# A change to a kernel

A Trainium2 kernel in raw Bass. Each change is traced through the code before it is run; then its result is given, and at the end why.

## The inputs

From the reference program:

~~~python
kernel_name = 'mk_perceiver_d2_seqx_r4_64f019'
~~~

The reference program's inputs, by name, type and shape:

~~~text
x: float32 [16, 64, 256]
ctx_1024: float32 [16, 256, 256]
mask_BxS2_ik0: int32 [16, 256]
L0_xattn_ln_l_w: float32 [256]
L0_xattn_ln_l_b: float32 [256]
L0_xattn_ln_c_w: float32 [256]
L0_xattn_ln_c_b: float32 [256]
L0_xattn_Wq: float32 [256, 1024]
L0_xattn_Wkv: float32 [256, 2048]
L0_xattn_Wo: float32 [1024, 256]
L0_xattn_bo: float32 [256]
L0_attn_wq: float32 [256, 64]
L0_attn_bq: float32 [64]
L0_attn_wqc: float32 [64, 128]
L0_attn_bqc: float32 [128]
L0_attn_wqr: float32 [256, 128]
L0_attn_bqr: float32 [128]
L0_attn_wkv: float32 [256, 64]
L0_attn_bkv: float32 [64]
L0_attn_wkr: float32 [256, 128]
L0_attn_bkr: float32 [128]
L0_attn_wkc: float32 [64, 128]
L0_attn_bkc: float32 [128]
L0_attn_wv: float32 [64, 256]
L0_attn_bv: float32 [256]
L0_attn_wo: float32 [256, 256]
L0_attn_bo: float32 [256]
L0_ffn_ln1_g: float32 [256]
L0_ffn_ln1_b: float32 [256]
L0_ffn_ln2_g: float32 [256]
L0_ffn_ln2_b: float32 [256]
L0_ffn_Wq: float32 [256, 256]
L0_ffn_Wk: float32 [256, 256]
L0_ffn_Wv: float32 [256, 256]
L0_ffn_Wo: float32 [256, 256]
L0_ffn_Wg: float32 [256, 8]
L0_ffn_W1: float32 [8, 256, 1024]
L0_ffn_b1: float32 [8, 1024]
L0_ffn_W2: float32 [8, 1024, 256]
L0_ffn_b2: float32 [8, 256]
L1_xattn_Wq: float32 [256, 256]
L1_xattn_bq: float32 [256]
L1_xattn_Wk: float32 [256, 256]
L1_xattn_bk: float32 [256]
L1_xattn_Wv: float32 [256, 256]
L1_xattn_bv: float32 [256]
L1_xattn_Wo: float32 [256, 256]
L1_xattn_bo: float32 [256]
L1_attn_W_Q: float32 [256, 256]
L1_attn_W_K: float32 [256, 256]
L1_attn_W_V: float32 [256, 256]
L1_attn_W_O: float32 [256, 256]
L1_ffn_k0: bool [512, 1024]
L1_ffn_k1: bool [1024, 1024]
L1_ffn_k2: bool [1024, 256]
L1_ffn_s0: float32 []
L1_ffn_s1: float32 []
L1_ffn_s2: float32 []
~~~

## The kernel

This version passes the check below. Parts that the changes do not touch are left out, as marked.

~~~python
from contextlib import ExitStack
import numpy as np
import concourse.bass as bass
from concourse import mybir
F32 = mybir.dt.float32
F32R = mybir.dt.float32r
BF16 = mybir.dt.bfloat16
U8 = mybir.dt.uint8
U32 = mybir.dt.uint32
I32 = mybir.dt.int32
ALU = mybir.AluOpType
ACT = mybir.ActivationFunctionType
AX_X = mybir.AxisListType.X
P = 128
B, N, D, S = 16, 64, 256, 256
T = B * N // P
KD = D // P
H = 16
INNER = 1024
VW = 66
XVW = 18
E, F = 8, 1024
# ... lines 23 to 32 left out
COLS = {}
# ... lines 34 to 38 left out
def build(nc, a, out):
    with ExitStack() as ctx:
        at = [(nc.sbuf_base + 31) // 32 * 32]
        def sb(name, shape, dt=F32):
            size = int(np.prod(shape[1:])) * (1 if dt == U8 else 2 if dt == BF16 else 4)
            here = at[0]
            at[0] += (size + 31) // 32 * 32
            assert at[0] <= nc.sbuf_usable_end, (name, at[0])
            return nc.alloc_sbuf_tensor_at(name, shape, dt, offset=here)
        def sem(name):
            return ctx.enter_context(nc.semaphore(name))
        ps = ctx.enter_context(nc.psum_tensor("ps", [P, 8, 512], F32))
# ... lines 51 to 54 left out
        ident = cst[:, C_IDENT:C_IDENT + P]
        identb = sb("identb", [P, P], BF16)
        causalb = sb("causalb", [P, N], BF16)
# ... lines 58 to 65 stand in the diff
        maskT = sb("maskT", [P, B, 2])
        maskTi = sb("maskTi", [P, B, 2], I32)
        padneg = sb("padneg", [P, B, S], BF16)
        head_of = cst[:, C_HEAD:C_HEAD + 8]
        par_of = cst[:, C_PAR:C_PAR + 2]
        w_sq_at = at[0]
# ... lines 72 to 89 left out
        def vec(name, i=0):
            at0, _ = COLS[name]
            return col[:, at0 + i:at0 + i + 1]
        gw = sb("gw", [P, T, 4])
        tri = nc.alloc_sbuf_tensor_at("tri", [P, P], BF16, offset=at[0])
# ... lines 95 to 119 left out
        before = sb("before", [P, P], BF16)
# ... lines 121 to 124 left out
        class X0:
# ... lines 126 to 128 left out
            latT = sb("x0latT", [P, KD, P])
# ... lines 130 to 136 left out
            pT = sb("x0pT", [P, 8, 512])
# ... lines 138 to 140 left out
            attT = sb("x0attT", [P, 8, P])
# ... lines 142 to 148 left out
        at[0] = mark
        h = sb("h", [P, D])
        h1_at = at[0]
        class SB:
            hT = sb("sa_hT", [P, KD, P])
            cqkvT = sb("cqkvT", [P, P])
            rope = sb("rope", [P, 4, P])
            qbd = [sb(f"sa_qbd{i}", [P, KD, 2, 2, N]) for i in range(3)]
# ... lines 157 to 164 stand in the diff
            attT = sb("sa_attT", [P, KD, P])
# ... lines 166 to 172 stand in the diff
        yg_at = mark1 + 4 * KD * F
        ew1 = [sb(f"ew{i}_1", [P, KD, F]) for i in range(NW)]
        ew2_at = at[0]
        ew2 = [sb(f"ew{i}_2", [P, FT, D]) for i in range(NW2)]
        ew2_lo = [nc.alloc_sbuf_tensor_at(f"ew{i}_2lo", [P, FT, D], F32R, offset=ew2_at + 4 * FT * D * i) for i in range(NW2)]
# ... lines 178 to 191 left out
        end_moe, at[0] = at[0], h1_at
# ... lines 193 to 196 left out
        at[0] = w_mla_at
# ... lines 198 to 200 left out
        at[0] = w_sq_at + 8 * D
# ... lines 202 to 204 left out
        at[0] = end_moe
        maskrow = nc.alloc_sbuf_tensor_at("maskrow", [P, B // 2, S], I32, offset=u_at)
        at[0] = mark1
# ... lines 208 to 211 left out
        class X1:
            cin = nc.alloc_sbuf_tensor_at("x1cin", [P, 2, 4, D], F32, offset=u_at)
            cT_hi, cT_lo = (nc.alloc_sbuf_tensor_at("x1cT_" + n, [P, KD, 512], F32R, offset=mark1 + o) for n, o in (("hi", 0), ("lo", 4 * D * 4)))
            w_hi, w_lo = (nc.alloc_sbuf_tensor_at("x1w_" + n, [P, KD, 2, D], F32R, offset=mark1 + 12 * KD * F + o) for n, o in (("hi", 0), ("lo", 4 * D * 4)))
            latT = sb("x1latT", [P, KD, P])
            qbd = [sb(f"x1qbd{i}", [P, KD, 2, 2, N]) for i in range(2)]
            kT = [sb(f"x1kT{i}", [P, KD, 512]) for i in range(2)]
            v = [sb(f"x1v{i}", [P, 4, H, XVW]) for i in range(2)]
            max = sb("x1max", [P, 2, 4, 2])
            neg = [sb(f"x1neg{i}", [P, 4, 32], BF16) for i in range(2)]
            negT = [sb(f"x1negT{i}", [P, P], BF16) for i in range(2)]
            rinv = sb("x1rinv", [P, H])
            att = sb("x1att", [P, D])
            attT = sb("x1attT", [P, KD, P])
            pT = sb("x1pT", [P, 2, 2, 4, 2, P])
        at[0] = mark2
# ... lines 228 to 235 left out
        ld = {k: sem("ld_" + k) for k in ("x", "rest", "const", "x0q", "x0k", "x0v", "x0o", "mla", "sq0", "sq1", "xw", "pad", "wg", "b2", "zero")}
# ... lines 237 to 278 left out
        LEAD = 5
        ITEMS = [("mla", _t) for _t in range(LEAD)]
# ... lines 281 to 294 left out
        ROWS = {(k, _t): n * T + _t for k, n in (("mla", 0), ("mlp", 5)) for _t in range(T)}
# ... lines 296 to 302 left out
        for _n in range(-2, 2 * T + 2):
# ... lines 304 to 313 left out
        def row_rstd(pool, t, s, phase, idx):
            var, one, tmp = rn_cur[:, s, 1:2], bass.ds(t, 1), rn_tmp[:, s, :]
# ... lines 316 to 331 left out
        def row_apply(dve, t, src, dsts, phase):
            idx, one = ROWS[phase, t], bass.ds(t, 1)
# ... lines 334 to 337 left out
        class Ring:
# ... lines 339 to 346 left out
            def bank(self, t, k):
                return self.banks[self.at[t, k] % len(self.banks)]
            def wait_emptied(self, eng, t, k):
                eng.wait_ge(*self.emptied[self.at[t, k]])
            def wait_filled(self, eng, t, k):
                eng.wait_ge(self.fill, self.at[t, k] + 1)
            def wait_free(self, pe, t, k):
                n = self.at[t, k] - len(self.banks)
                if n >= 0:
                    pe.wait_ge(*self.emptied[n])
        class SA:
            fill = sem("sa_fill")
            by_act = sem("sa_by_act")
            by_dve = sem("sa_by_dve")
            tri = sem("sa_tri")
            tables = sem("sa_tables")
            ready = sem("sa_ready")
            frame = sem("sa_frame")
            v_frame = sem("sa_v_frame")
            roped0 = sem("sa_roped0")
            roped = sem("sa_roped")
# ... lines 368 to 377 stand in the diff
        class C0:
            fill, by_act, by_dve = SA.fill, SA.by_act, SA.by_dve
            A_hi = sem("c0_A_hi")
            w_hi = sem("c0_w_hi")
            w_lo = sem("c0_w_lo")
# ... lines 383 to 386 left out
            exp = sem("c0_exp")
            clip = sem("c0_clip")
            pv = sem("c0_pv")
# ... lines 390 to 393 left out
        FILLS = [(("x0", 0), k) for k in ("cT0", "cT1", "K0", "K1", "lat", "K2", "K3", "q0", "q1", "A00", "A01", "A10", "A11", "v0", "v1", "A20", "A21", "A30", "A31")]
# ... lines 395 to 415 left out
        for _lo, _hi in SPANS:
            if _lo:
                FILLS += X1_FILLS
            for _n in range(_lo, _hi + (1 if _lo else 4)):
                def _at(m, *kinds):
                    return [(m, k) for k in kinds if _lo <= m < _hi]
                def _routed(m, k):
# ... lines 423 to 429 stand in the diff
                    else:
                        f = 3 * (_n - _hi + 2)
                        FILLS += _ff("h", f, f + 1) + _at(_n - 1, "pv") + _ff("h", *range(f + 2, min(f + 3, FT))) + _ff("T", 4, 5) * (_n == _hi) + _at(_n - 1, "T", "y")
                    continue
                FILLS += _at(_n + 2, *(("lat", "rope", "qkc") if is_mla(_n + 2) else ("k", "q") if not _lo or _n > _lo else ())) + _at(_n - 1, "pv")
                _early = mla_pair(_n + 2)
                FILLS += _routed(_n - 3, "router") + _at(_n + 2, "v") + _at(_n + 3, "hT") * _early + _at(_n - 1, "T", "y")
# ... lines 437 to 440 left out
        RS = Ring([ps[:, i, :] for i in range(4)], FILLS, ("cT1", "q1", "K1", "K3", "v1", "v3", "v5", "v7", "T1", "rope", "k", "pv", "y", "y2", "router", "rank"),
                  SA.fill, SA.by_act, SA.by_dve, _more)
        QS = ps[:, 4:8, :]
# ... lines 444 to 446 left out
        def wait_emptied(eng, t, k):
            RS.wait_emptied(eng, ("x0", t), k)
        def wait_filled(eng, t, k):
            RS.wait_filled(eng, ("x0", t), k)
        def wait_bank(pe, t, k):
            RS.wait_free(pe, ("x0", t), k)
        S_BANK, PV_BANK = (4, 5), 6
        def pe_x0(pe):
# ... lines 455 to 511 left out
            def fill_v(t, i):
                tok, half = i // 2, i % 2
# ... lines 514 to 572 left out
            def fill_y_half(t, what):
                half = ("y", "y2").index(what)
# ... lines 575 to 623 left out
        def act_x0(act):
# ... lines 625 to 649 left out
            def exp(t, u):
                act.wait_ge(C0.scores, 8 * t + u + 1)
                nc.scalar.activation(g.pT[:, u, :], ps[:, S_BANK[u % 2], :], ACT.Exp, scale=64.0 ** -0.5).then_inc(C0.exp, 1)
            def attT(t):
# ... lines 654 to 694 left out
        def self_tables(dve):
            nc.vector.tensor_copy(identb[:, :], ident).then_inc(setup, 1)
            nc.vector.tensor_copy(causalb[:, :], cst[:, C_CAUSAL:C_CAUSAL + N]).then_inc(setup, 1)
            nc.vector.tensor_reduce(row_is[:, :], ident.rearrange("p (r c) -> p c r", c=32)[:, 0:8, :], AX_X, ALU.add).then_inc(setup, 1)
            dve.wait_ge(setup, 3)
            nc.vector.tensor_copy(one_row[:, :], row_is[:, 0:1].broadcast_to((P, P)))
            for i in range(2):
                nc.vector.tensor_tensor(pick_row[:, i, :], row_is[:, i:i + 1].broadcast_to((P, P)), row_is[:, 2 + i:3 + i].broadcast_to((P, P)), ALU.add)
            for b in range(2):
                half = slice(64 * b, 64 * b + 64)
                nc.vector.memset(frame[half, (1 - b) * XVW:(1 - b) * XVW + XVW], 0.0)
                nc.vector.memset(frame[half, b * XVW:b * XVW + 16], 0.0)
                last = nc.vector.memset(frame[half, b * XVW + 16:b * XVW + XVW], 1.0)
# ... lines 708 to 720 stand in the diff
                xt = x[:, t, :]
                srcs = [g.cin[:, t % 2, k, :] for k in range(4)] + [xt]
# ... lines 723 to 726 left out
                elif part == 1:
# ... lines 728 to 736 left out
            def cT(t):
                wait_filled(dve, t, "cT1")
                nc.vector.tensor_scalar(g.cT[:, 1, :], bank_of(t, "cT1"), vec("ln_c_w", 1), vec("ln_c_b", 1), ALU.mult, ALU.add).then_inc(C0.by_dve, 1)
            def cT_split(t):
# ... lines 741 to 744 left out
                nc.vector.tensor_tensor(g.cT_lo[t % 2][:, :, :], g.cT[:, :, :], g.cT_hi[t % 2][:, :, :].bitcast(F32), ALU.subtract).then_inc(C0.cT_lo, 1)
# ... lines 746 to 761 left out
            def attend(t, pg):
                n = 2 * t + pg
                dve.wait_ge(C0.pv, n + 1)
                pv = ps[:, PV_BANK:PV_BANK + 2, 0:4 * VW].rearrange("p a (j d) -> p a j d", j=4)
# ... lines 766 to 769 left out
            def attT(t):
# ... lines 771 to 866 left out
        class C1:
            fill, by_act, by_dve = SA.fill, SA.by_act, SA.by_dve
            w_hi = sem("c1_w_hi")
            w_lo = sem("c1_w_lo")
# ... lines 871 to 874 left out
            neg_hi = sem("c1_neg_hi")
            neg = sem("c1_neg")
            e_ps = sem("c1_e_ps")
            exp = sem("c1_exp")
# ... lines 879 to 881 left out
        class R1:
            def bank(t, k):
                return RS.bank(("x1", t), k)
            def wait_emptied(eng, t, k):
                RS.wait_emptied(eng, ("x1", t), k)
            def wait_filled(eng, t, k):
                RS.wait_filled(eng, ("x1", t), k)
            def wait_free(pe, t, k):
                RS.wait_free(pe, ("x1", t), k)
        Q1 = ps[:, 4:8, :]
        def pe_x1(pe):
            g = X1
            def fill_cT(t, i):
# ... lines 895 to 899 left out
                last.then_inc(C1.fill, 1)
            def fill_lat(t):
                pe.wait_ge(rn_done, ROW_BASE["x1"] + t + 1)
                R1.wait_free(pe, t, "lat")
                for i in range(KD):
                    last = nc.tensor.transpose(R1.bank(t, "lat")[:, i * P:i * P + P], h[:, i * P:i * P + P], ident)
                last.then_inc(C1.fill, 1)
            def fill_q(t):
                R1.wait_emptied(pe, t, "lat")
# ... lines 909 to 915 stand in the diff
                if i == 0:
                    if t == 0:
                        pe.wait_ge(C1.w_lo, 1)
# ... lines 919 to 926 left out
                last.then_inc(C1.fill, 1)
            def fill_v(t, i):
# ... lines 929 to 935 left out
                last.then_inc(C1.fill, 1)
            def quad_free(t, b, of_exp):
                if of_exp:
                    pe.wait_ge(C1.max, 2 * t + 2) if b == 0 else pe.wait_ge(C1.exp, 4 * t + 2)
# ... lines 940 to 960 left out
            def fill_neg(t, b):
                pe.wait_ge(C1.neg, 2 * t + b + 1)
                R1.wait_free(pe, t, f"neg{b}")
                nc.tensor.transpose(R1.bank(t, f"neg{b}")[:, 0:N].bitcast(BF16), g.neg[b][:, :, :].rearrange("p r c -> p (r c)"), identb[:, :]).then_inc(C1.fill, 1)
            def exponents(t, b):
                R1.wait_emptied(pe, t, f"neg{b}")
                quad_free(t, b, True)
                for kt in range(2):
                    keys = slice(b * S + kt * P, b * S + kt * P + P)
                    for hf in range(2):
                        at0 = (2 * kt + hf) * P
                        for r in range(4):
                            nc.tensor.matmul(Q1[:, r, at0:at0 + P], pick_row[32 * r:32 * r + 32, hf, :], g.negT[b][32 * r:32 * r + 32, :],
                                             start=True, stop=False, skip_group_check=True)
                        for r in range(4):
                            last = nc.tensor.matmul(Q1[:, r, at0:at0 + P], g.kT[t % 2][32 * r:32 * r + 32, hf, keys],
                                                    g.qbd[t % 2][32 * r:32 * r + 32, hf, b, :, :].rearrange("p a n -> p (a n)"),
                                                    start=False, stop=True, skip_group_check=True)
                last.then_inc(C1.e_ps, 1)
            def fill_pv(t, half):
                if half == 0:
                    pe.wait_ge(C1.exp, 4 * t + 4)
                    if t == 0:
                        pe.wait_ge(C1.ones, 1)
                    R1.wait_emptied(pe, t, "v0")
                    R1.wait_emptied(pe, t, "v1")
                    R1.wait_free(pe, t, "pv")
                for hd in range(8 * half, 8 * half + 8):
                    hf, r, par = hd // 8, hd // 2 % 4, hd % 2
                    for kt in range(2):
                        for b in range(2):
                            last = nc.tensor.matmul(R1.bank(t, "pv")[64 * b:64 * b + 64, hd * XVW:hd * XVW + XVW],
                                                    g.pT[:, b, kt, r, hf, par * N:par * N + N], g.v[t % 2][:, 2 * b + kt, hd, :],
                                                    start=(kt == 0), stop=(kt == 1), skip_group_check=True)
                if half == 1:
                    last.then_inc(C1.fill, 1)
            def fill_T(t):
                R1.wait_emptied(pe, t, "pv")
                R1.wait_free(pe, t, "T")
                for i in range(KD):
                    last = nc.tensor.transpose(R1.bank(t, "T")[:, i * P:i * P + P], g.att[:, i * P:i * P + P], ident)
                last.then_inc(C1.fill, 1)
            def fill_y(t):
# ... lines 1004 to 1010 stand in the diff
                fill_k(0, 1)
                fill_v(0, 0)
# ... lines 1013 to 1041 left out
        def act_x1(act):
# ... lines 1043 to 1057 left out
            def neg(t, b):
                R1.wait_filled(act, t, f"neg{b}")
                nc.scalar.activation(g.negT[b][:, :], R1.bank(t, f"neg{b}")[:, 0:N].bitcast(BF16), ACT.Copy).then_inc(C1.by_act, 1)
            def exps(t, b):
                act.wait_ge(C1.e_ps, 2 * t + b + 1)
                if t > 0:
                    R1.wait_filled(act, t - 1, "pv")
                for kt in range(2):
                    nc.scalar.activation(g.pT[:, b, kt, :, :, :].rearrange("p r f n -> p r (f n)"), Q1[:, :, kt * S:kt * S + S], ACT.Exp,
                                         bias=maskT[:, 2 * t + b, kt:kt + 1], scale=0.25).then_inc(C1.exp, 1)
            def attT(t):
# ... lines 1069 to 1090 left out
        def dve_x1(dve):
# ... lines 1092 to 1124 left out
            def attend(t):
# ... lines 1126 to 1128 left out
                pv = R1.bank(t, "pv")[:, 0:H * XVW].rearrange("p (h d) -> p h d", h=H)
# ... lines 1130 to 1195 left out
        def pe_self(pe, span, last):
# ... lines 1197 to 1212 left out
            def fill_rope(n):
# ... lines 1214 to 1218 left out
                last.then_inc(SA.fill, 1)
            def fill_qkc(n):
# ... lines 1221 to 1224 left out
                last.then_inc(SA.fill, 1)
            def fill_qk(n, what):
# ... lines 1227 to 1233 left out
                last.then_inc(SA.fill, 1)
            def fill_v(n):
                RS.wait_free(pe, n, "v")
                if ITEMS[n][0] == "mla":
                    last = nc.tensor.matmul(RS.bank(n, "v")[:, 0:D], g.cqkvT[:, :], w_mlac[:, 2 * P:2 * P + D], start=True, stop=True)
                else:
                    for k in range(KD):
                        last = nc.tensor.matmul(RS.bank(n, "v")[:, 0:D], g.hT[:, k, :], square(n)[:, k, 2, :], start=(k == 0), stop=(k == 1))
                last.then_inc(SA.fill, 1)
# ... lines 1243 to 1251 stand in the diff
                    pe.wait_ge(C0.exp, 8 * T)
                    pe.wait_ge(C0.att, 2 * T)
                if mla:
                    pe.wait_ge(SA.rope, ITEMS[n][1] + 1)
# ... lines 1256 to 1258 left out
                causal = ITEMS[n][0] != "ffn"
                if causal:
                    for r in range(4):
                        nc.tensor.matmul(QS[:, r, 0:D], identb[:, :], causalb[:, :].rearrange("p (o n) -> p o n", o=1).broadcast_to((P, 4, N)),
# ... lines 1263 to 1312 stand in the diff
                for k in range(KD):
                    last = nc.tensor.transpose(RS.bank(n, "T")[:, k * P:k * P + P], g.att[:, k * P:k * P + P], ident)
                last.then_inc(SA.fill, 1)
            def fill_y(n):
# ... lines 1317 to 1321 left out
                last.then_inc(SA.fill, 1)
            def fill_mT(n):
# ... lines 1324 to 1327 left out
                last.then_inc(SA.fill, 1)
            def fill_router(n):
# ... lines 1330 to 1333 left out
                last.then_inc(SA.fill, 1)
# ... lines 1335 to 1378 left out
            else:
# ... lines 1380 to 1402 left out
                RS.wait_free(pe, ("x1", t), "pv")
                keep_clock(RS.bank(("x1", t), "pv"), 3)
# ... lines 1405 to 1407 left out
                x1_T(t)
                fill_qk(lo + 2, "q")
# ... lines 1410 to 1434 stand in the diff
                            ff_rows(pe, 4)
# ... lines 1436 to 1442 stand in the diff
                        ff_rows(pe, 3)
                    continue
                if is_mla(n + 2):
                    fill_lat(n + 2)
                    if n == lo + 1:
                        fill_rope(n + 2)
                    if ahead:
# ... lines 1450 to 1475 stand in the diff
                if final == 1:
                    place(3)
                if final == 2:
                    place(5)
                if front:
# ... lines 1481 to 1487 left out
                if final == 0:
                    place(0)
# ... lines 1490 to 1496 stand in the diff
                    fill_hT(n + 3)
                if routed(span, n - 2):
# ... lines 1499 to 1509 left out
        def act_self(act, span, last):
# ... lines 1511 to 1521 left out
            def lat(n):
                RS.wait_filled(act, n, "lat")
                nc.scalar.activation(g.cqkvT[:, :], RS.bank(n, "lat")[:, 0:P], ACT.Gelu, bias=vec("bqkv")).then_inc(SA.by_act, 1)
            def qkc(n):
# ... lines 1526 to 1530 left out
                nc.scalar.activation(g.kT[n % 3][:, 0, :], bank[:, P:2 * P], ACT.Gelu, bias=vec("bkc")).then_inc(SA.by_act, 1)
            def rope(n):
                act.wait_ge(SA.roped, ITEMS[n][1] + 1)
                for par in range(2):
                    nc.scalar.activation(g.qbd[n % 3][:, 1, :, par, :], g.rope[:, 0, :].rearrange("p (b n) -> p b n", b=2), ACT.Gelu, scale=par_of[:, par:par + 1])
                nc.scalar.activation(g.kT[n % 3][:, 1, :], g.rope[:, 2, :], ACT.Gelu).then_inc(SA.rope, 1)
            def q(n):
                RS.wait_filled(act, n, "q")
                for par in range(2):
                    last = nc.scalar.activation(g.qbd[n % 3][:, :, :, par, :], RS.bank(n, "q")[:, 0:D].rearrange("p (k b n) -> p k b n", k=2, b=2), ACT.Copy,
                                                scale=par_of[:, par:par + 1])
                last.then_inc(SA.by_act, 1)
            def v(n):
                RS.wait_filled(act, n, "v")
                act.wait_ge(SA.v_frame, 3 * span + 3)
                for b in range(2):
# ... lines 1547 to 1558 stand in the diff
                attT_b = g.attT[:, :, :].rearrange("p k (b n) -> p k b n", b=2)
                if ITEMS[n][0] == "mla":
                    for k in range(KD):
                        last = nc.scalar.activation(attT_b[:, k, :, :], bank[:, k, :, :], ACT.Identity, bias=vec("bv0", k))
                else:
                    last = nc.scalar.activation(attT_b, bank, ACT.Copy)
                last.then_inc(SA.by_act, 1)
            def mT(n):
# ... lines 1567 to 1569 left out
                last.then_inc(SA.by_act, 1)
            if span == 0:
                act.wait_ge(SA.tables, 2)
# ... lines 1573 to 1577 left out
                hT(lo + 1)
                lat(lo + 1)
# ... lines 1580 to 1585 stand in the diff
                t = T - 1
                hT(lo)
# ... lines 1588 to 1595 left out
                v(lo + 1)
                hT(lo + 2)
# ... lines 1598 to 1607 stand in the diff
                        ff_relu(act, i)
                if span == 1 and n == hi:
# ... lines 1610 to 1618 left out
                elif front:
# ... lines 1620 to 1623 left out
                        ff_upper(act, 1)
                    v(n + 2)
# ... lines 1626 to 1632 stand in the diff
                    mT(n - 2)
                if span == 0 and n in (2, 4):
# ... lines 1635 to 1637 left out
                    ff_upper(act, 3)
                if span == 1 and lo + 2 <= n < lo + 6:
# ... lines 1640 to 1646 stand in the diff
            row_apply(dve, t, x[:, t, :], [h[:, :]], stage)
        def dve_self(dve, span, last):
            lo, hi = SPANS[span]
            g = SB
            def norm(n):
                stage, t = ITEMS[n]
# ... lines 1653 to 1664 left out
            def v(n):
                RS.wait_filled(dve, n, "v")
                dve.wait_ge(SA.v_frame, 3 * span + 3)
                for b in range(2):
                    half = slice(64 * b, 64 * b + 64)
                    last = nc.vector.tensor_copy(g.v[n % 3][half, :, b, 0:16], RS.bank(n, "v")[half, 0:D].rearrange("p (h d) -> p h d", h=H))
                last.then_inc(SA.by_dve, 1)
            def k(n):
                RS.wait_filled(dve, n, "k")
                nc.vector.tensor_copy(g.kT[n % 3][:, :, :], RS.bank(n, "k")[:, 0:D].rearrange("p (k n) -> p k n", k=KD)).then_inc(SA.by_dve, 1)
            def maximum(n):
# ... lines 1676 to 1686 stand in the diff
                    RS.wait_filled(dve, n - 1, "T")
                pv = RS.bank(n, "pv")[:, 0:H * XVW].rearrange("p (j b d) -> p j b d", j=8, b=2)
                rinv = g.rinv[:, :].rearrange("p (j b) -> p j b", b=2)
                nc.vector.reciprocal(rinv, pv[:, :, :, 16]).then_inc(SA.rinv, 1)
                dve.wait_ge(SA.rinv, n + 1)
                nc.vector.tensor_tensor(g.att[:, :].rearrange("p (b j d) -> p j b d", b=2, j=8), pv[:, :, :, 0:16],
                                        g.rinv[:, :].rearrange("p (j b o) -> p j b o", b=2, o=1).broadcast_to((P, 8, 2, 16)), ALU.mult).then_inc(SA.by_dve, 1)
# ... lines 1694 to 1709 left out
            dve.wait_ge(SA.ready, span + 1)
# ... lines 1711 to 1739 left out
            for n in range(lo, hi + (4, 1)[span]):
                ahead, front, back = lo <= n + 1 < hi, n + 2 < hi, lo <= n - 1 < hi
# ... lines 1742 to 1850 left out
        class MO:
# ... lines 1852 to 1861 left out
            exp = sem("mo_exp")
# ... lines 1863 to 1867 left out
            w_hi = sem("mo_w_hi")
            w_lo = sem("mo_w_lo")
# ... lines 1870 to 1921 left out
        def route_slot_top(dve, a, b):
# ... lines 1923 to 1973 left out
            if a is not None:
                dve.wait_ge(MO.route, ROUTE[t, "slot_e"])
                dve.wait_ge(MO.top, TOP[t, "pick"])
                nc.vector.tensor_tensor(pslot[:, t, :, :], pick[:, t, :, :], each(slot_e[:, :].rearrange("p (o e) -> p o e", o=1), (2, E)), ALU.mult).then_inc(MO.route, 1)
# ... lines 1978 to 1987 left out
        def expert_upper(act, b, i):
# ... lines 1989 to 1992 left out
            nc.scalar.activation(ew2_hi[b % 2][:, sl, :], ew2[b % NW2][:, sl, :], ACT.Copy).then_inc(MO.w_hi, 1)
        def expert_lower(dve, b, i):
            sl = slice(NF * i, NF * i + NF)
            dve.wait_ge(MO.w_hi, NP * b + i + 1)
            nc.vector.tensor_tensor(ew2_lo[b % NW2][:, sl, :], ew2[b % NW2][:, sl, :], ew2_hi[b % 2][:, sl, :].bitcast(F32), ALU.subtract).then_inc(MO.w_lo, 1)
# ... lines 1998 to 2007 stand in the diff
                    pe.wait_ge(MO.gate, 1)
                    pe.wait_ge(MO.xT, NB)
                else:
                    pe.wait_ge(MO.gT, 1)
                for t in range(4):
                    last = nc.tensor.transpose(ps[:, XT_BANK, t * P:t * P + P], gate[:, 4 * i + t, :], ident)
# ... lines 2014 to 2218 left out
        class FF:
            w0 = sem("ff_w0")
            w = sem("ff_w")
            scale = sem("ff_scale")
# ... lines 2223 to 2236 left out
        def act_ff_weights(act, t):
            act.wait_ge(ld_ff, 48)
            one = bass.ds(t, 1)
# ... lines 2240 to 2378 left out
        def _(sp):
            def whole(dst, src, s):
                sp.dma_start(dst, src).then_inc(s, 16)
            def weight(name):
                return a[name].rearrange("(k p) n -> p k n", p=P)
# ... lines 2384 to 2410 left out
            sp.wait_ge(pool_setup, 4)
# ... lines 2412 to 2417 left out
            for i, w in enumerate("QKVO"):
                whole(w_sq[1][:, :, i, :], weight("L1_attn_W_" + w), ld["sq1"])
            with sp.Fori(0, T // 2 - 1) as i:
                for s in range(2):
                    sp.wait_ge(ln_done, 2 * (2 * i + s) + 2)
                    ctx_tile(0, 2 * i + s + 2, s)
# ... lines 2424 to 2431 stand in the diff
            nothing = padneg.rearrange("p b s -> p (b s)").bitcast(F32)
            for i, n in enumerate((8, 8, 7)):
                whole(moe_in.rearrange("(p r) d -> p (r d)", p=P)[:, 8 * D * i:8 * D * i + n * D], nothing[:, 0:n * D], ld["zero"])
            def rows_of(b):
                sp.wait_ge(MO.xT_ps, max(b - NG, 1))
                sp.dma_start(xg[b % NG][:, :], block_rows(moe_in, b)).then_inc(ld_xg[b % NG], 16)
            def expert_in(b):
                if b < E:
                    return slice(b, b + 1)
                sp.wait_ge(MO.owner, 1)
                return bass.ds(sp.value_load(owner_i[0:1, b - E:b - E + 1], min_val=0, max_val=E - 1), 1)
            def first_of(b):
                sp.wait_ge(MO.h_ps, NP * (b - NW + 1))
                expert_first(b, expert_in(b))
            def second_of(b):
                if b < NW2:
                    sp.wait_ge(MO.xT_ps, 1)
                    sp.wait_ge(MO.b1x, 1)
                else:
                    sp.wait_ge(MO.o_ps, NP * (b - NW2 + 1))
                expert_second(b, expert_in(b))
            def store_of(b):
                sp.wait_ge(MO.y_sb, b + 1)
                sp.dma_start(block_rows(moe_out, b), ysb[b % NY][:, :]).then_inc(y_stored[b % NY], 16)
            sp.wait_ge(MO.spread, 16 * 2 * T)
            for b in range(PLACED, PLACED + NG):
                rows_of(b)
            for b in range(NB):
                if b in (0, 4):
                    i = b // 4
                    if i > 0:
                        sp.wait_ge(MO.pad, i)
# ... lines 2464 to 2471 left out
                else:
                    store_of(b - 1)
                    if b + NW - 1 < NB:
                        first_of(b + NW - 1)
                    if b + NW2 - 1 < NB:
# ... lines 2477 to 2482 stand in the diff
            store_of(NB - 1)
            for t in range(2, T):
                R1.wait_filled(sp, t - 2, "cT1")
                ctx_tile(1, t, t % 2)
            sp.wait_ge(C1.x_done, T)
            whole(raw0[:, :, :], weight("L1_ffn_k0"), ld_ff)
# ... lines 2489 to 2491 left out
            for c in range(4):
                sp.wait_ge(FF.y_free, 2 * c + 4)
                sp.dma_start(out_v[:, 2 * c:2 * c + 2, :], x[:, 2 * c:2 * c + 2, :]).then_inc(stored, 16)
            sp.wait_ge(stored, 64)
            sp.wait_ge(dve_go, T + 2 * (2 * T + len(ROW_BASE) * T))
            sp.wait_ge(pool_go, len(ROW_BASE) * T + T)
# ... lines 2498 to 2513 left out
        def _(act):
# ... lines 2515 to 2519 left out
            x1 = x1_tiles()
# ... lines 2521 to 2523 left out
        def _(dve):
# ... lines 2525 to 2528 left out
            x1 = x1_tiles()
# ... lines 2530 to 2532 left out
        def _(pe):
# ... lines 2534 to 2538 left out
            x1 = x1_tiles()
# ... lines 2540 to 2543 left out
def _tables(i):
# ... lines 2545 to 2556 left out
    half = lambda v: np.concatenate([v[64:], v[:64]])
# ... lines 2558 to 2585 left out
~~~

## The check

Each version is built for the chip and then run in the instruction-level simulator with its race detector on. The run must end, and the outputs must be finite and agree with the reference within bounds. A version can fail by a data race, a semaphore race, a deadlock, NaN or inf, wrong values, a read of memory that it has not written, or a refusal by the build. The simulator fills memory that was never written with NaN and refuses most reads of bytes that still belong to an earlier tile. The race detector takes semaphore waits and drains, with what follows from them, as order. Queue order serves between TensorE's matmuls and transposes, except in the row-tile case below; on another engine it does not order a compute instruction's write after an earlier compute instruction's read, whatever the distance. It also counts as data races, when nothing orders them, two engines on one PSUM bank and 32-partition quadrant, reads included; two matmuls from different row tiles of one tiling mode into one bank and quadrant; and two Pool instructions in which different Q7 cores both read or both write the same 16 partitions, the cores being counted from each operand's start partition. A wait on an engine's compute instruction covers its earlier compute instructions. Most reads of SBUF or PSUM bytes last written under another tensor's name are refused, padding included.

## Change 1, to the kernel above

~~~diff
--- before.py
+++ after.py
@@ -58,8 +58,6 @@
         one_row = sb("one_row", [P, P], BF16)
         frame = sb("frame", [P, 2 * XVW])
         pick_row = sb("pick_row", [P, 2, P], BF16)
-        pick_neg = sb("pick_neg", [P, 2, P], BF16)
-        causalTb = sb("causalTb", [P, N], BF16)
         bqc_par = sb("bqc_par", [P, 2])
         exp_next = sb("exp_next", [P, 1])
         row_is = sb("row_is", [P, 8])
@@ -157,8 +155,6 @@
             kT = [sb(f"sa_kT{i}", [P, KD, P]) for i in range(3)]
             v = [sb(f"sa_v{i}", [P, H, 2, XVW]) for i in range(3)]
             max = sb("sa_max", [P, 4, 4])
-            neg = sb("sa_neg", [P, 4, 32], BF16)
-            negT = sb("sa_negT", [P, P], BF16)
             pT = sb("sa_pT", [P, 4, D])
             rinv = sb("sa_rinv", [P, H])
             att = sb("sa_att", [P, D])
@@ -166,7 +162,9 @@
             mT = sb("sa_mT", [P, KD, P])
         u_at = at[0]
         u = sb("u", [P, T, D])
-        xw = sb("xw", [P, KD, 4, D])
+        xw_at = at[0]
+        xw = sb("xw", [P, 4, KD, D])
+        sa_P = [nc.alloc_sbuf_tensor_at(f"sa_P{i}", [P, 4, D], F32, offset=xw_at + 16 * D * i) for i in range(2)]
         ffs = sb("ffs", [P, 2])
         minus1 = sb("minus1", [P, 1])
         mark1 = at[0]
@@ -368,10 +366,10 @@
             rope = sem("sa_rope")
             s_ps = sem("sa_s_ps")
             max = sem("sa_max")
-            neg_hi = sem("sa_neg_hi")
-            neg = sem("sa_neg")
-            e_ps = sem("sa_e_ps")
+            shift = sem("sa_shift")
             exp = sem("sa_exp")
+            P_T = sem("sa_P_T")
+            pT = sem("sa_pT")
             rinv = sem("sa_rinv")
             x_bias = sem("sa_x_bias")
             x_done = sem("sa_x_done")
@@ -423,7 +421,6 @@
                     return [(m, k)] if routed(_lo, m) else []
                 def _ff(kind, *which):
                     return [(("ff", t), kind) for t in which] if _lo else []
-                FILLS += _at(_n, "neg")
                 if _lo and _n >= _hi - 3:
                     if _n == _hi - 3:
                         FILLS += _at(_n + 2, "k", "q") + _at(_n - 1, "pv") + _ff("T", 0, 1) + _at(_n + 2, "v") + _at(_n - 1, "T", "y") + _ff("T", 2, 3)
@@ -708,13 +705,7 @@
             last.then_inc(SA.frame, 1)
             route_start(dve)
             dve.wait_ge(SA.tri, 1)
-            nc.vector.tensor_scalar(bqc_par[:, :], par_of, vec("bqc"), None, ALU.mult).then_inc(SA.tables, 1)
-            for b in range(2):
-                nc.vector.tensor_copy(causalTb[64 * b:64 * b + 64, :], tri[64 * b:64 * b + 64, 64 * b:64 * b + 64])
-                for hf in range(2):
-                    one = row_is[:, 2 * b + hf:2 * b + hf + 1], row_is[:, 4 + 2 * b + hf:5 + 2 * b + hf]
-                    last = nc.vector.tensor_tensor(pick_neg[:, hf, 64 * b:64 * b + 64], one[0].broadcast_to((P, N)), one[1].broadcast_to((P, N)), ALU.add)
-            last.then_inc(SA.tables, 1)
+            nc.vector.tensor_scalar(bqc_par[:, :], par_of, vec("bqc"), None, ALU.mult).then_inc(SA.tables, 2)
         def dve_x0(dve):
             g = X0
             def norm(t, part):
@@ -909,7 +900,7 @@
                 R1.wait_free(pe, t, "q")
                 for i in range(KD):
                     for k in range(KD):
-                        last = nc.tensor.matmul(R1.bank(t, "q")[:, i * P:i * P + P], xw[:, k, 0, i * P:i * P + P], g.latT[:, k, :],
+                        last = nc.tensor.matmul(R1.bank(t, "q")[:, i * P:i * P + P], xw[:, 0, k, i * P:i * P + P], g.latT[:, k, :],
                                                 start=(k == 0), stop=(k == KD - 1))
                 last.then_inc(C1.fill, 1)
             def fill_k(t, i):
@@ -1004,7 +995,7 @@
                 R1.wait_emptied(pe, t, "T")
                 R1.wait_free(pe, t, "y")
                 for k in range(KD):
-                    last = nc.tensor.matmul(R1.bank(t, "y")[:, 0:D], g.attT[:, k, :], xw[:, k, 3, :], start=(k == 0), stop=(k == KD - 1))
+                    last = nc.tensor.matmul(R1.bank(t, "y")[:, 0:D], g.attT[:, k, :], xw[:, 3, k, :], start=(k == 0), stop=(k == KD - 1))
                 last.then_inc(C1.fill, 1)
             def tiles():
                 fill_k(0, 0)
@@ -1243,9 +1234,9 @@
             def scores(n):
                 mla = ITEMS[n][0] == "mla"
                 if n > lo + 1:
-                    pe.wait_ge(SA.exp, n - 1)
+                    pe.wait_ge(SA.pT, n - 1)
                 elif n > lo:
-                    pe.wait_ge(SA.max, n)
+                    pe.wait_ge(SA.shift, n)
                 elif n > 0:
                     pe.wait_ge(C1.exp, 4 * T)
                 else:
@@ -1263,50 +1254,33 @@
                                          start=True, stop=False, skip_group_check=True)
                 for b in range(2):
                     for hf in range(2):
-                        at0 = (2 * b + hf) * N
+                        at0 = (2 * hf + b) * N
                         for r in range(4):
                             last = nc.tensor.matmul(QS[:, r, at0:at0 + N], g.qbd[n % 3][32 * r:32 * r + 32, hf, b, :, :].rearrange("p a n -> p (a n)"),
                                                     g.kT[n % 3][32 * r:32 * r + 32, hf, b * N:b * N + N], start=not causal, stop=True, skip_group_check=True)
                 last.then_inc(SA.s_ps, 1)
-            def fill_neg(n):
-                pe.wait_ge(SA.neg, n + 1)
-                RS.wait_free(pe, n, "neg")
-                nc.tensor.transpose(RS.bank(n, "neg")[:, 0:N].bitcast(BF16), g.neg[:, :, :].rearrange("p r c -> p (r c)"), identb[:, :]).then_inc(SA.fill, 1)
-            def exponents(n):
-                RS.wait_emptied(pe, n, "neg")
+            def transposes(n):
+                pe.wait_ge(SA.exp, n + 1)
                 if n + 1 < hi:
-                    pe.wait_ge(SA.max, n + 2)
+                    pe.wait_ge(SA.shift, n + 2)
                 else:
-                    pe.wait_ge(SA.exp, n)
-                causal = ITEMS[n][0] != "ffn"
-                if causal:
-                    for r in range(4):
-                        nc.tensor.matmul(QS[:, r, 0:D], identb[:, :], causalTb[:, :].rearrange("p (o n) -> p o n", o=1).broadcast_to((P, 4, N)),
-                                         start=True, stop=False, skip_group_check=True)
-                for hf in range(2):
-                    for r in range(4):
-                        nc.tensor.matmul(QS[:, r, hf * P:hf * P + P], pick_neg[32 * r:32 * r + 32, hf, :], g.negT[32 * r:32 * r + 32, :],
-                                         start=not causal, stop=False, skip_group_check=True)
-                    for b in range(2):
-                        for r in range(4):
-                            last = nc.tensor.matmul(QS[64 * b:64 * b + 64, r, hf * P:hf * P + P], g.kT[n % 3][32 * r:32 * r + 32, hf, b * N:b * N + N],
-                                                    g.qbd[n % 3][32 * r:32 * r + 32, hf, b, :, :].rearrange("p a n -> p (a n)"),
-                                                    start=False, stop=True, skip_group_check=True)
-                last.then_inc(SA.e_ps, 1)
-            def fill_pv(n, half):
-                if half == 0:
-                    pe.wait_ge(SA.exp, n + 1)
-                    pe.wait_ge(SA.v_frame, 3 * span + 3)
-                    RS.wait_emptied(pe, n, "v")
-                    RS.wait_free(pe, n, "pv")
-                for j in range(4 * half, 4 * half + 4):
+                    pe.wait_ge(SA.pT, n)
+                for r in range(4):
+                    for hf in range(2):
+                        last = nc.tensor.transpose(QS[:, r, hf * P:hf * P + P], sa_P[n % 2][:, r, hf * P:hf * P + P], ident)
+                last.then_inc(SA.P_T, 1)
+            def fill_pv(n):
+                pe.wait_ge(SA.pT, n + 1)
+                pe.wait_ge(SA.v_frame, 3 * span + 3)
+                RS.wait_emptied(pe, n, "v")
+                RS.wait_free(pe, n, "pv")
+                for j in range(8):
                     r, par = divmod(j, 2)
                     for hf in range(2):
                         at_p = hf * P + par * N
                         last = nc.tensor.matmul(RS.bank(n, "pv")[64 * hf:64 * hf + 64, 2 * j * XVW:2 * j * XVW + 2 * XVW], g.pT[:, r, at_p:at_p + N],
                                                 g.v[n % 3][:, 8 * hf + j, :, :].rearrange("p b d -> p (b d)"), start=True, stop=True, skip_group_check=True)
-                if half == 1:
-                    last.then_inc(SA.fill, 1)
+                last.then_inc(SA.fill, 1)
             def fill_T(n):
                 RS.wait_emptied(pe, n, "pv")
                 RS.wait_free(pe, n, "T")
@@ -1410,25 +1384,21 @@
                 x1_y(t)
             for n in range(lo, hi + (4, 1)[span]):
                 here, ahead, front, back = lo <= n < hi, lo <= n + 1 < hi, n + 2 < hi, lo <= n - 1 < hi
-                if here:
-                    fill_neg(n)
                 if span == 1 and n >= hi - 3:
                     f = 3 * (n - hi + 2)
                     if ahead:
                         scores(n + 1)
                     if n == hi - 3:
                         fill_qk(n + 2, "k")
-                        fill_pv(n - 1, 0)
                         fill_qk(n + 2, "q")
-                        fill_pv(n - 1, 1)
+                        fill_pv(n - 1)
                         ff_rows(pe, 0)
                         ff_rows(pe, 1)
                         fill_v(n + 2)
                     else:
                         ff_hidden(pe, f)
-                        fill_pv(n - 1, 0)
                         ff_hidden(pe, f + 1)
-                        fill_pv(n - 1, 1)
+                        fill_pv(n - 1)
                         if f + 2 < FT:
                             ff_hidden(pe, f + 2)
                         else:
@@ -1436,7 +1406,7 @@
                             ff_rows(pe, 5)
                     fill_T(n - 1)
                     if here:
-                        exponents(n)
+                        transposes(n)
                     fill_y(n - 1)
                     if n == hi - 3:
                         ff_rows(pe, 2)
@@ -1450,26 +1420,22 @@
                         scores(n + 1)
                     if n != lo + 1:
                         fill_rope(n + 2)
-                    if back:
-                        fill_pv(n - 1, 0)
                     fill_qkc(n + 2)
                     if back:
-                        fill_pv(n - 1, 1)
+                        fill_pv(n - 1)
                 else:
                     if ahead:
                         scores(n + 1)
                     begun = span == 1 and n == lo
                     if front and not begun:
                         fill_qk(n + 2, "k")
-                    if back:
-                        fill_pv(n - 1, 0)
                     if front and not begun:
                         fill_qk(n + 2, "q")
                     if span == 0 and hi - 2 <= n <= hi:
                         RS.wait_free(pe, n - 1, "T")
                         keep_clock(RS.bank(n - 1, "T"), 3 if n == hi - 2 else 2)
                     if back:
-                        fill_pv(n - 1, 1)
+                        fill_pv(n - 1)
                 final = n - hi if span == 0 else None
                 if routed(span, n - 3):
                     fill_router(n - 3)
@@ -1490,7 +1456,7 @@
                 if back:
                     fill_T(n - 1)
                 if here:
-                    exponents(n)
+                    transposes(n)
                 if back:
                     fill_y(n - 1)
                 if not early and n + 3 < hi:
@@ -1547,12 +1513,14 @@
                     half = slice(64 * b, 64 * b + 64)
                     last = nc.scalar.activation(g.v[n % 3][half, :, b, 0:16], RS.bank(n, "v")[half, 0:D].rearrange("p (h d) -> p h d", h=H), ACT.Copy)
                 last.then_inc(SA.by_act, 1)
-            def neg(n):
-                RS.wait_filled(act, n, "neg")
-                nc.scalar.activation(g.negT[:, :], RS.bank(n, "neg")[:, 0:N].bitcast(BF16), ACT.Copy).then_inc(SA.by_act, 1)
             def exps(n):
-                act.wait_ge(SA.e_ps, n + 1)
-                nc.scalar.activation(g.pT[:, :, :], QS[:, :, 0:D], ACT.Exp, scale=0.25).then_inc(SA.exp, 1)
+                act.wait_ge(SA.shift, n + 1)
+                nc.scalar.activation(sa_P[n % 2][:, :, :], sa_P[n % 2][:, :, :], ACT.Exp, scale=0.25).then_inc(SA.exp, 1)
+            def pT(n):
+                act.wait_ge(SA.P_T, n + 1)
+                if n > lo:
+                    RS.wait_filled(act, n - 1, "pv")
+                nc.scalar.activation(g.pT[:, :, :], QS[:, :, 0:D], ACT.Copy).then_inc(SA.pT, 1)
             def attT(n):
                 RS.wait_filled(act, n, "T")
                 bank = RS.bank(n, "T")[:, 0:D].rearrange("p (b k n) -> p k b n", b=2, k=KD)
@@ -1580,6 +1548,7 @@
                 qkc(lo + 1)
                 hT(lo + 2)
                 rope(lo + 1)
+                exps(lo)
             else:
                 act.wait_ge(pool_setup, 9)
                 x1_neg, x1_attT, x1_exps = last
@@ -1598,10 +1567,9 @@
                 x1_exps(t, 1)
                 x1_attT(t)
                 q(lo + 2)
+                exps(lo)
             for n in range(lo, hi + (2, 1)[span]):
-                here, front, back = lo <= n < hi, n + 2 < hi, lo <= n - 1 < hi
-                if here:
-                    neg(n)
+                here, ahead, front, back = lo <= n < hi, n + 1 < hi, n + 2 < hi, lo <= n - 1 < hi
                 if span == 1 and n > hi - 3:
                     f = 3 * (n - hi + 2)
                     for i in range(f, min(f + 3, FT)):
@@ -1626,7 +1594,9 @@
                 if back:
                     attT(n - 1)
                 if here:
-                    exps(n)
+                    pT(n)
+                if ahead:
+                    exps(n + 1)
                 if n + 3 < hi and not mla_pair(n + 2):
                     hT(n + 3)
                 if routed(span, n - 2):
@@ -1640,7 +1610,7 @@
                     for i in range(2):
                         act_ff_weights(act, 2 * (n - lo - 2) + i)
         def self_begin(dve, span):
-            nc.vector.memset(SB.neg[:, :, :], 0.0).then_inc(SA.ready, 1)
+            dve.sem_inc(SA.ready, 1)
             if span == 1:
                 R1.wait_filled(dve, T - 1, "lat")
             stage, t = ITEMS[SPANS[span][0]]
@@ -1676,11 +1646,14 @@
                 dve.wait_ge(SA.s_ps, n + 1)
                 nc.vector.tensor_reduce(g.max[:, :, :], QS[:, :, 0:D].rearrange("p r (f k) -> p r f k", f=4), AX_X, ALU.max).then_inc(SA.max, 1)
                 dve.wait_ge(SA.max, n + 1)
-                if n > lo:
-                    RS.wait_filled(dve, n - 1, "neg")
-                nc.vector.tensor_scalar(g.neg[:, :, 0:4], g.max[:, :, :], -1.0, None, ALU.mult).then_inc(SA.neg_hi, 1)
-                dve.wait_ge(SA.neg_hi, n + 1)
-                nc.vector.scalar_tensor_tensor(g.neg[:, :, 4:8], g.max[:, :, :], -1.0, g.neg[:, :, 0:4], ALU.mult, ALU.subtract).then_inc(SA.neg, 1)
+                if n > 1:
+                    dve.wait_ge(SA.P_T, n - 1)
+                if span == 1 and n == lo:
+                    RS.wait_filled(dve, ("x1", T - 1), "q")
+                if span == 1 and n == lo + 1:
+                    RS.wait_filled(dve, ("x1", T - 1), "y")
+                nc.vector.tensor_tensor(sa_P[n % 2][:, :, :].rearrange("p r (f k) -> p r f k", f=4), QS[:, :, 0:D].rearrange("p r (f k) -> p r f k", f=4),
+                                        g.max[:, :, :].rearrange("p r (f o) -> p r f o", o=1).broadcast_to((P, 4, 4, N)), ALU.subtract).then_inc(SA.shift, 1)
             def attend(n):
                 RS.wait_filled(dve, n, "pv")
                 if n > lo:
@@ -1998,10 +1971,10 @@
         def x1_weights_upper(act):
             act.wait_ge(ld["xw"], 64)
             act.wait_ge(MO.h_ps, NP * (NB - NW + 1))
-            nc.scalar.activation(X1.w_hi[:, :, :, :], xw[:, :, 1:3, :], ACT.Copy).then_inc(C1.w_hi, 1)
+            nc.scalar.activation(X1.w_hi[:, :, :, :], xw[:, 1:3, :, :].rearrange("p w k d -> p k w d"), ACT.Copy).then_inc(C1.w_hi, 1)
         def x1_weights_lower(dve):
             dve.wait_ge(C1.w_hi, 1)
-            nc.vector.tensor_tensor(X1.w_lo[:, :, :, :], xw[:, :, 1:3, :], X1.w_hi[:, :, :, :].bitcast(F32), ALU.subtract).then_inc(C1.w_lo, 1)
+            nc.vector.tensor_tensor(X1.w_lo[:, :, :, :], xw[:, 1:3, :, :].rearrange("p w k d -> p k w d"), X1.w_hi[:, :, :, :].bitcast(F32), ALU.subtract).then_inc(C1.w_lo, 1)
         def pe_moe(pe, x1_cT):
             def gates_T(i):
                 if i == 0:
@@ -2424,8 +2397,6 @@
             sp.wait_ge(C0.x_done, T)
             sp.wait_ge(pool_setup, 8)
             whole(b2[0:E, :], a["L0_ffn_b2"], ld["b2"])
-            for i, w in enumerate(("Wq", "Wk", "Wv", "Wo")):
-                whole(xw[:, :, i, :], weight("L1_xattn_" + w), ld["xw"])
             for e in range(NW):
                 expert_first(e, slice(e, e + 1))
                 expert_second(e, slice(e, e + 1))
@@ -2477,6 +2448,10 @@
                         second_of(b + NW2 - 1)
                 if b + PLACED + NG < NB:
                     rows_of(b + PLACED + NG)
+                if b == 9:
+                    sp.wait_ge(SA.P_T, 2 * T)
+                    for i, w in enumerate(("Wq", "Wk", "Wv", "Wo")):
+                        whole(xw[:, i, :, :], weight("L1_xattn_" + w), ld["xw"])
                 if b in (10, 11):
                     sp.wait_ge(MO.pad, 2)
                     ctx_tile(1, b - 10, b - 10)
~~~

### Trace

1. The hunks, in the diff's order:
- `pick_neg` and `causalTb` go, and so do `SB.neg` and `SB.negT`.
- `xw` becomes [P,4,KD,D]. `sa_P[0..1]` ([P,4,D] F32) is laid over it.
- Semaphores `shift`, `P_T` and `pT` replace `neg_hi`, `neg` and `e_ps`.
- Ring entry "neg" goes. `SA.tables` gets one increment of 2.
- The x1 reads of `xw` get the new index order.
- `scores` changes its waits and column blocks. `fill_neg`/`exponents` become `transposes`, and `fill_pv` becomes one piece.
- ACT: `exps` runs in place on `sa_P`, `pT` copies QS to `g.pT`, and `exps(lo)` joins the prelude.
- DVE: `self_begin` uses `sem_inc`, and `maximum` subtracts the maximum into `sa_P`.
- The w_hi/w_lo views are rearranged. The xw DMAs move to b == 9 behind `SA.P_T` 2*T.

2. Bytes. `xw` is 4*2*256*4 = 8192 per partition. Each `sa_P` is 4096, at offsets 0 and 16*256 = 4096, so the pair fills it exactly. `sa_P[0]` covers Wq and Wk, `sa_P[1]` covers Wv and Wo. Allocations only shrink, so no space sum is needed.

3. Values. `scores` puts query (par, n) on the partition and block 2*hf+b, key k, on the column. `transposes` turns columns hf*128..+128 into partitions (b, key) and columns (par, query). `fill_pv` reads `g.pT[:, r, hf*P+par*N ...]` against `g.v[:, 8*hf+j]` with j = 2r+par, the layout the old exponents had. The causal mask is added per query row over all four 64-key blocks, so a changed block order does not alter it. Exp of 0.25*(s-max) matches the old scale, and the ones column still normalises. The finer maximum (per f block) stays per head and batch. Values agree.

4. Operands. The subtract reads one PSUM tensor and one SBUF tensor, with three free dims and a zero step on `max`, which suits VectorE. The transposes are fp32 from SBUF, 128x128 into one bank each. The ACT and DVE views of `xw` have three free dims. All are legal.

5. Are the QS banks 4 to 7 reused too early? T = 8 and span 0 is n = 0..15.
- n=0: `scores(0)`, then `scores(1)` waits shift 1.
- `transposes(0)` waits exp 1 and shift 2, so `maximum(1)` has read QS.
- `scores(2)` waits pT 1, so ACT has read the transposed block.
- Middle, n=7: `scores(8)` waits pT 7, `transposes(7)` waits exp 8 and shift 9.
- Last, n=15: `transposes(15)` waits pT 15, and exp 16 implies shift 16.
Every change of writer has its reader waited for.

6. Is `g.max` overwritten while the previous subtract reads it? The reduce of n+1 waits s_ps n+2. Before `scores(n+1)`, PE passed `transposes(n-1)` with shift n+1, which is the subtract of n. For lo+1 it is `pe.wait_ge(SA.shift, n)`. This closes on semaphores rather than on VectorE's queue.

7. Is `sa_P[n%2]` rewritten early? `maximum(n)` waits P_T n-1, which is item n-2: n=2 waits 1, n=15 waits 14. ACT's in-place exp waits shift n+1, and PE waits exp n+1. Each read sees bytes written under the `sa_P` name.

8. Is `g.pT` free when ACT copies? For n > lo, ACT waits pv n-1 filled. At span 1's lo, PE's pv(15) lies far behind the x1 work that ACT has already waited for. `fill_pv` waits pT n+1.

9. Deadlock: ACT's iteration n runs `pT(n)` then `exps(n+1)`. `pT(n)` needs `transposes(n)`, which needs exp n+1 (previous iteration or prelude) and shift n+2. `maximum(n+1)` needs `scores(n+1)`, issued earlier, and P_T n. The prelude's `exps(lo)` stands where `neg(lo)` stood and asks for less. No cycle appears.

10. Ring order. "neg" left FILLS, PE and ACT together. "pv" keeps its place after "k","q" or "qkc". In the tail, the order h f, h f+1, pv agrees with `_ff("h", f, f + 1) + pv`, since `ff_hidden(pe, f + 1)` comes before the single `fill_pv`. Counts match.

11. Did the old e_ps wait protect something else? `rope(n)` on ACT rewrites `qbd[n%3]`, last read by `scores(n-3)`. ACT's `pT(n-3)` waited P_T n-2, which PE raised after those scores. `kT` and `v` follow their own filled waits. Covered.

12. xw load and its reverse. SP waits P_T 16 before the four DMAs, so every span 0 PE read is finished. ACT waits ld 64, DVE waits w_hi, PE waits w_lo. In span 1, n=16 writes `sa_P[0]` after x1 "q" of tile 7. PE had passed w_lo, so ACT's and DVE's reads of Wk are covered as well. n=17 writes over Wo after "y" of tile 7. On PE, `x1_y` precedes `scores(17)`, so the wait adds no cycle.

13. Does `sa_P` meet X0's buffers? From `mark`, `h` and SB take about 28 KB and `u` 8 KB, so `sa_P` starts near 36 KB. X0 may reach there, and the old load waited C0.x_done T. The printed `scores(0)` waits C0.exp 8*T and C0.att 2*T. Which X0 buffer lies there, and the end of x0 on PE, are left out. This stays an open risk.

14. `dve.sem_inc(SA.ready, 1)` replaces a memset's completion increment. Such an increment does not prove earlier VectorE work complete if it is a sequencer instruction and VectorE has neither waited for that work nor drained. The memset it guarded is gone. Other reliance on `ready` would be in left-out lines.

15. `then_inc(SA.tables, 2)`: ACT waits 2, and one increment meets it once `bqc_par` is written. The Trainium skill (its guidance overview) speaks of compute semaphores moving by 1. Nothing printed shows a refusal of 2, so a small risk remains. `tri` loses its reader, which needs no wait.

16. No printed line gives a fault. The riskiest new access is the `sa_P` write over `xw`. Its reuse closes by P_T n-1, by SP's P_T 2*T and by the x1 "q" and "y" waits. The overlap with X0 and the weaker `ready` remain as possible races. The forecast is a pass, and a data race would be the first alternative.

Verdict before the run: it passes the check (chance of passing: 69 in 100).

### Result

The version passed the check. It also gave the right result on a Trainium2 chip.

## Why change 1 passed

A near version failed with a data race:

~~~text
PsumBankConflict: PSUM bank conflict (core 0): PE WRITE(ps) and the earlier Activation READ(ps) both use PSUM bank 4, partitions 0-31, and nothing orders them: the earlier instruction is Activation instruction #233 and engine PE is only synchronized with Activation instructions through #231.
Prior Instruction I-2176 : ACT Activation wait:S[sa_P_T]>=1 out=[dt.float32@sa_pT_151_set:[[1024, 128], [1, 1024]]] in=[dt.float32@ps_set+2304:[[4096, 128], [512, 4], [1, 256]], 0, 1, 0] func=ActivationFunctionType.Copy  update:S[sa_pT]++1
[cut]
~~~

From that version to this one:

~~~diff
--- before.py
+++ after.py
@@ -1234,5 +1234,7 @@
             def scores(n):
                 mla = ITEMS[n][0] == "mla"
-                if n > lo:
+                if n > lo + 1:
+                    pe.wait_ge(SA.pT, n - 1)
+                elif n > lo:
                     pe.wait_ge(SA.shift, n)
                 elif n > 0:
@@ -1260,7 +1262,11 @@
             def transposes(n):
                 pe.wait_ge(SA.exp, n + 1)
+                if n + 1 < hi:
+                    pe.wait_ge(SA.shift, n + 2)
+                else:
+                    pe.wait_ge(SA.pT, n)
                 for r in range(4):
                     for hf in range(2):
-                        last = nc.tensor.transpose(QS[:, r, D + hf * P:D + hf * P + P], sa_P[n % 2][:, r, hf * P:hf * P + P], ident)
+                        last = nc.tensor.transpose(QS[:, r, hf * P:hf * P + P], sa_P[n % 2][:, r, hf * P:hf * P + P], ident)
                 last.then_inc(SA.P_T, 1)
             def fill_pv(n):
@@ -1515,5 +1521,5 @@
                 if n > lo:
                     RS.wait_filled(act, n - 1, "pv")
-                nc.scalar.activation(g.pT[:, :, :], QS[:, :, D:2 * D], ACT.Copy).then_inc(SA.pT, 1)
+                nc.scalar.activation(g.pT[:, :, :], QS[:, :, 0:D], ACT.Copy).then_inc(SA.pT, 1)
             def attT(n):
                 RS.wait_filled(act, n, "T")
~~~

The place most easily broken is the shared use of PSUM banks 4 to 7. `scores`, DVE's `maximum`, `transposes` and ACT's `pT` all work in `QS[:, r, 0:D]`. Each change of user has a wait. `transposes(n)` waits `SA.shift, n + 2`, so DVE has finished reading the scores of n+1, which are then needed only in `sa_P`. `scores(n)` beyond lo+1 waits `SA.pT, n - 1`, so ACT has copied out the transposes of n-2. In the last trip, exp n+1 implies shift n+1 and `SA.pT, n` covers the previous copy.

The near version put the transposes in columns D to 2D of the same banks, and its `scores` waited only for `SA.shift, n`. Its message names ACT's first copy, which waits `S[sa_P_T]>=1` and reads `ps_set+2304`, that is bank 4 from column 256. PE's write to bank 4 had no wait covering it. The writer is likely `scores(2)`: shift 2 comes from DVE and says nothing about `pT(0)`. Disjoint columns do not help. The deciding rule, in the message and in the Trainium skill's PSUM page, is that two engines may not be in one bank and quadrant unordered, reads included.

The trace in hindsight. The forecast was right. Step 5 decided it: pT 1 before `scores(2)`, shift 2 before `transposes(0)`, and pT 15 before `transposes(15)` all recount correctly.

Step 3 is false in "The finer maximum (per f block)": the reduction line with `f=4` is unchanged, so the maximum has the same grain as before, one per 64-key block.

Steps 13 and 14 left doubts that rested on left-out lines (X0's buffers under `sa_P`, other users of `SA.ready`). The pass settles both for this version in the checker, as it does step 15's doubt about an increment of 2.

To carry over. When a change gives a new producer and reader turns in PSUM banks that other engines already use, list every change of user per bank and quadrant and find a wait on the last reader. Moving to other columns of the same bank does not replace that wait.
